# A change to a kernel

A Trainium2 kernel in Tile for eight cores. Each change is traced through the code before it is run; then its result is given, and at the end why.

## The reference

~~~python
import numpy as np
import jax
import jax.numpy as jnp
def _softmax(x, axis=-1):
    return jax.nn.softmax(x, axis=axis)
def _gelu(x):
    return jax.nn.gelu(x, approximate=True)
def _silu(x):
    return jax.nn.silu(x)
def _sigmoid(x):
    return jax.nn.sigmoid(x)
def _layernorm(x, axis=-1, eps=1e-05):
    m = jnp.mean(x, axis=axis, keepdims=True)
    v = jnp.var(x, axis=axis, keepdims=True)
    return (x - m) / jnp.sqrt(v + eps)
def _scatter_add(tgt, idx, src, axis=0):
    return tgt.at[idx].add(src)
def _segment_sum(src, seg, n):
    return jax.ops.segment_sum(src, seg, n)
kernel_name = 'mk_seq_postln_d1_jaxref_r2_72dee5'
def setup_float32(seed: int=0):
    np.random.seed(seed)
    _w = jnp.asarray
    def _L0_attn_setup():
        import jax, jax.numpy as jnp
        import numpy as np
        D_MODEL = 512
        NUM_HEADS = 16
        B, S = (1, 2048)
        key = jax.random.key(0)
        kx, kq, kk, kv, ko = jax.random.split(key, 5)
        std = (1.0 / D_MODEL) ** 0.5
        def trunc(k):
            return std * jax.random.truncated_normal(k, -3.0, 3.0, (D_MODEL, D_MODEL), dtype=jnp.float32)
        return {'x': jax.random.normal(kx, (B, S, D_MODEL), dtype=jnp.float32), 'W_Q': trunc(kq), 'W_K': trunc(kk), 'W_V': trunc(kv), 'W_O': trunc(ko)}
    _L0_attn_in = _L0_attn_setup()
    def _L0_ffn_setup():
        import jax, jax.numpy as jnp
        import numpy as np
        B, S, D, E = (2, 1024, 512, 8)
        key = jax.random.key(0)
        ks = jax.random.split(key, 5)
        x = jax.random.normal(ks[0], (B, S, D), dtype=jnp.float32)
        router_w = jax.random.normal(ks[1], (E, D), dtype=jnp.float32) * 0.02
        router_b = jnp.zeros((E,), dtype=jnp.float32)
        expert_w = jax.random.normal(ks[2], (E, D, D), dtype=jnp.float32) * 0.02
        expert_b = jnp.zeros((E, D), dtype=jnp.float32)
        return {'x': x, 'router_w': router_w, 'router_b': router_b, 'expert_w': expert_w, 'expert_b': expert_b}
    _L0_ffn_in = _L0_ffn_setup()
    _d = {'L0_attn_x': _L0_attn_in['x'], 'L0_attn_W_Q': _L0_attn_in['W_Q'], 'L0_attn_W_K': _L0_attn_in['W_K'], 'L0_attn_W_V': _L0_attn_in['W_V'], 'L0_attn_W_O': _L0_attn_in['W_O'], 'L0_ffn_router_w': _L0_ffn_in['router_w'], 'L0_ffn_router_b': _L0_ffn_in['router_b'], 'L0_ffn_expert_w': _L0_ffn_in['expert_w'], 'L0_ffn_expert_b': _L0_ffn_in['expert_b']}
    _x0 = _d['L0_attn_x']
    _d['L0_attn_x'] = jax.random.normal(jax.random.fold_in(jax.random.key(0), 1), (8, 1024, 512), dtype=_x0.dtype)
    del _x0
    return _d
def reference_float32(L0_attn_x, L0_attn_W_Q, L0_attn_W_K, L0_attn_W_V, L0_attn_W_O, L0_ffn_router_w, L0_ffn_router_b, L0_ffn_expert_w, L0_ffn_expert_b):
    def _L0_attn_ref(x, W_Q, W_K, W_V, W_O):
        import jax, jax.numpy as jnp
        import numpy as np
        D_MODEL = 512
        NUM_HEADS = 16
        B, S = (1, 2048)
        Bx, Sx, Dm = x.shape
        H = NUM_HEADS
        d_attn = Dm // H
        Q = x @ W_Q.T
        K = x @ W_K.T
        V = x @ W_V.T
        Q = Q.reshape(Bx, Sx, H, d_attn).transpose(0, 2, 1, 3)
        K = K.reshape(Bx, Sx, H, d_attn).transpose(0, 2, 1, 3)
        V = V.reshape(Bx, Sx, H, d_attn).transpose(0, 2, 1, 3)
        scale = 1.0 / jnp.sqrt(jnp.asarray(d_attn, dtype=x.dtype))
        attn = jnp.einsum('bhqd,bhkd->bhqk', Q, K) * scale
        causal = jnp.tril(jnp.ones((Sx, Sx), dtype=bool))
        attn = jnp.where(causal, attn, jnp.asarray(-jnp.inf, dtype=attn.dtype))
        probs = jax.nn.softmax(attn, axis=-1)
        y = jnp.einsum('bhqk,bhkd->bhqd', probs, V)
        y = y.transpose(0, 2, 1, 3).reshape(Bx, Sx, Dm)
        return y @ W_O.T
    def _L0_ffn_ref(x, router_w, router_b, expert_w, expert_b):
        import jax, jax.numpy as jnp
        import numpy as np
        B, S, D, E = (2, 1024, 512, 8)
        logits = jnp.einsum('bsd,ed->bse', x, router_w) + router_b
        probs = jax.nn.softmax(logits, axis=-1)
        weights = jnp.max(probs, axis=-1)
        top1 = jnp.argmax(probs, axis=-1)
        y_all = jnp.einsum('bsd,eod->bseo', x, expert_w) + expert_b
        y = jnp.take_along_axis(y_all, top1[:, :, None, None], axis=2)[:, :, 0, :]
        out = y * weights[:, :, None]
        return out
    x = L0_attn_x
    x = _layernorm(x + _L0_attn_ref(x, L0_attn_W_Q, L0_attn_W_K, L0_attn_W_V, L0_attn_W_O), axis=-1)
    x = _layernorm(x + _L0_ffn_ref(x, L0_ffn_router_w, L0_ffn_router_b, L0_ffn_expert_w, L0_ffn_expert_b), axis=-1)
    return x
_drawn_inputs = setup_float32
def setup_float32(seed=0):
    import zlib
    import numpy as np
    out = dict(_drawn_inputs(seed))
    spreads = {'L0_ffn_router_b': (0.0, 0.1), 'L0_ffn_expert_b': (0.0, 0.347)}
    factors = {}
    for name, (base, spread) in spreads.items():
        noise = np.random.default_rng([zlib.crc32(name.encode()), seed]).standard_normal(out[name].shape)
        drawn = base * np.exp(spread * noise) if base else spread * noise
        out[name] = jnp.asarray(drawn.astype(out[name].dtype))
    for name, factor in factors.items():
        out[name] = (out[name] * factor).astype(out[name].dtype)
    return out
def setup_inputs():
    return {k: jnp.asarray(v).astype(jnp.bfloat16) for k, v in setup_float32(0).items()}
def reference(**inputs):
    out = reference_float32(**{k: v.astype(jnp.float32) for k, v in inputs.items()})
    return jax.tree.map(lambda v: v.astype(jnp.bfloat16), out)
~~~

## The kernel

This version passes the check below.

~~~python
from collections import deque
from contextlib import ExitStack
from concourse import mybir
import concourse.bass as bass
from concourse.libnrt import ArmIdentity
from concourse.replica_groups import get_dma_mask_from_physical
ALL = ("core_a", "core_b", "hbm")
def input_shard_spec():
    return {
        "L0_ffn_expert_w": (ALL, None, None),
    }
GROUPS = [(0, 1, 2, 3), (4, 5)]
GOF = {t: g for g, ts in enumerate(GROUPS) for t in ts}
NGS = [len(ts) + 7 for ts in GROUPS]
NG = max(NGS)
PER = [1.3, 1.3, 1.3, 1.7, 1.8]
FLAG = 6
LO, HI = 1e-15, 1e15
BLOCKS = [(0, 256), (256, 256), (512, 256), (768, 128), (896, 128)]
def tag(f, n):
    f.nm = n
    return f
BY_LOGICAL = {a.logical: a for a in (ArmIdentity(k, n=128) for k in range(128))}
def mask_to_0(arm, r):
    base = arm.logical - arm.logical % 8
    return get_dma_mask_from_physical(int(BY_LOGICAL[base + r]), int(BY_LOGICAL[base]))
def kernel(tc, ins, outs):
    nc = tc.nc
    bf = mybir.dt.bfloat16
    f32 = mybir.dt.float32
    ACT = mybir.ActivationFunctionType
    ALU = mybir.AluOpType
    AX = mybir.AxisListType
    out = outs[0]
    x = ins["L0_attn_x"]
    W = [ins["L0_attn_W_" + c] for c in "QKVO"]
    rw, rb = ins["L0_ffn_router_w"], ins["L0_ffn_router_b"]
    ew, eb = ins["L0_ffn_expert_w"], ins["L0_ffn_expert_b"]
    NT = 8
    groups = [list(range(8))]
    with ExitStack() as st:
        cst = st.enter_context(tc.sbuf_pool(name="cst", bufs=1))
        wk = st.enter_context(tc.sbuf_pool(name="wk", bufs=2))
        pp = st.enter_context(tc.sbuf_pool(name="pp", bufs=3))
        ps_s = st.enter_context(tc.psum_pool(name="ps_s", bufs=5))
        ps_m = st.enter_context(tc.psum_pool(name="ps_m", bufs=3))
        dr = st.enter_context(tc.tile_pool(name="dr", bufs=1, space=bass.MemoryType.DRAM))
        ident = cst.tile([128, 128], bf, name="ident")
        ones = cst.tile([128, 128], bf, name="ones")
        desc = cst.tile([128, 8], f32, name="desc")
        mhalf = cst.tile([128, 1], f32, name="mhalf")
        i32 = mybir.dt.int32
        trii = cst.tile([128, 128], bf, name="trii")
        tri = cst.tile([128, 128], bf, name="tri")
        thr = cst.tile([128, 8, 4], f32, name="thr")
        low = cst.tile([128, 8, 8], f32, name="low")
        tix = cst.tile([128, NG, 8], f32, name="tix")
        ohall = cst.tile([128, NT, 8], bf, name="ohall")
        wall = cst.tile([128, NT], f32, name="wall")
        ohpad = cst.tile([128, 2, 128], bf, name="ohpad")
        ebp = cst.tile([128, 512], bf, name="ebp")
        rbb = cst.tile([128, 8], bf, name="rbb")
        xn = cst.tile([128, NT, 512], bf, name="xn")
        wn = cst.tile([128, 4, 4, 512], bf, name="wn")
        en = cst.tile([128, 4, 512], bf, name="en")
        xv = x.rearrange("b (t p) d -> p b t d", p=128)
        def wv(i):
            return W[i].rearrange("(t p) d -> p t d", p=128)
        nc.scalar.dma_start(out=wn[:, 0], in_=wv(0))
        nc.scalar.dma_start(out=wn[:, 2], in_=wv(2))
        for arm in tc.SwitchCoreId([mybir.EngineType.SP], n=128):
            mine = xv[:, arm.logical % 8]
            nc.sync.dma_start(out=xn[:, 0:2], in_=mine[:, 0:2])
            nc.sync.dma_start(out=wn[:, 1], in_=wv(1))
            nc.sync.dma_start(out=xn[:, 2:NT], in_=mine[:, 2:NT])
        nc.sync.dma_start(out=wn[:, 3], in_=wv(3))
        nc.sync.dma_start(out=en[:], in_=ew[0].rearrange("(t p) d -> p t d", p=128))
        rwn = cst.tile([8, 512], bf, name="rwn")
        nc.sync.dma_start(out=rwn[:], in_=rw[:, :])
        nc.vector.memset(ebp[:], 0.0)
        nc.sync.dma_start(out=ebp[0:8, :], in_=eb[:, :])
        nc.sync.dma_start(out=rbb[:], in_=rb[:].unsqueeze(0).to_broadcast([128, 8]))
        zer = cst.tile([128, 512], bf, name="zer")
        nc.vector.memset(zer[:], 0.0)
        nc.vector.memset(ones[:], 1.0)
        nc.vector.memset(mhalf[:], -0.5)
        nc.gpsimd.affine_select(out=ident[:], in_=ones[:], pattern=[[-1, 128]], compare_op=ALU.is_equal, fill=0.0, base=0, channel_multiplier=1)
        nc.vector.memset(ohpad[:], 0.0)
        nc.gpsimd.affine_select(out=tri[:], in_=ones[:], pattern=[[1, 128]], compare_op=ALU.is_gt, fill=0.0, base=0, channel_multiplier=-1)
        nc.gpsimd.affine_select(out=trii[:], in_=ones[:], pattern=[[1, 128]], compare_op=ALU.is_ge, fill=0.0, base=0, channel_multiplier=-1)
        nc.vector.memset(low[:], 1.0)
        nc.gpsimd.affine_select(out=low[:], in_=low[:], pattern=[[1, 8], [-1, 8]], compare_op=ALU.is_gt, fill=0.0, base=0, channel_multiplier=0)
        nc.gpsimd.iota(thr[:], pattern=[[0, 8], [128, 4]], base=0, channel_multiplier=0, allow_small_or_imprecise_dtypes=True)
        nc.gpsimd.iota(tix[:], pattern=[[1, NG], [0, 8]], base=0, channel_multiplier=0, allow_small_or_imprecise_dtypes=True)
        nc.gpsimd.iota(desc[:], pattern=[[-1, 8]], base=8, channel_multiplier=0, allow_small_or_imprecise_dtypes=True)
        xT = cst.tile([128, 4, 1024], bf, name="xT")
        wT = cst.tile([128, 4, 4, 512], bf, name="wT")
        eT = cst.tile([128, 4, 512], bf, name="eT")
        eTall = cst.tile([128, 8, 2048], bf, name="eTall")
        rwT = cst.tile([128, 4, 8], bf, name="rwT")
        QK = cst.tile([128, 4, 2, 1024], bf, name="QK")
        V = cst.tile([128, NT, 16, 33], bf, name="V")
        nc.vector.memset(V[:, :, :, 32:33], 1.0)
        rcall = cst.tile([128, NT, 16], f32, name="rcall")
        x1 = cst.tile([128, NT, 512], bf, name="x1")
        gat = [dr.tile([8, 128, 512], bf, name=f"gat{t}")[:].rearrange("r p f -> p r f") for t in range(3)]
        gat += [wn[:, 0:2].rearrange("p a b f -> p (a b) f"), wn[:, 2:4].rearrange("p a b f -> p (a b) f")]
        gat += [cst.tile([128, 8, 514 if t == FLAG else 512], bf, name=f"gat{t}")[:] for t in range(5, 8)]
        nc.vector.memset(gat[FLAG][:, :, 512:514], 0.0)
        xs = [dr.tile([n * 128, 512], bf, name=f"xs{g}") for g, n in enumerate(NGS)]
        ys = [dr.tile([n * 128, 512], bf, name=f"ys{g}") for g, n in enumerate(NGS)]
        xg0 = cst.tile([128, NGS[0], 512], bf, name="xg0")
        yg = xn
        sloti = cst.tile([128, NT], i32, name="sloti")
        tei = [cst.tile([128, n], i32, name=f"tei{g}") for g, n in enumerate(NGS)]
        evac = [0]
        def copy_alt(o, i):
            evac[0] += 1
            if evac[0] % 2:
                nc.vector.tensor_copy(o, i)
            else:
                nc.scalar.copy(o, i)
        def transpose4(dst, srcs, cp):
            p = ps_m.tile([128, 4, 128], bf, name="tp", tag="m")
            for j, s in enumerate(srcs):
                nc.tensor.transpose(p[:, j], s, ident[:])
            cp(dst, p[:])
        def do_xT(t, cp):
            transpose4(xT[:, :, t * 128:(t + 1) * 128], [xn[:, t, c * 128:(c + 1) * 128] for c in range(4)], cp)
        def do_wT(i, c, cp):
            transpose4(wT[:, i, c].rearrange("p (t o) -> p t o", t=4), [wn[:, i, t, c * 128:(c + 1) * 128] for t in range(4)], cp)
        def do_qk(hg, t0, n, cp):
            for i0 in range(0, n, 256):
                pq = ps_m.tile([128, 2, 256], f32, name="pq", tag="m")
                ts = slice(t0 + i0, t0 + i0 + 256)
                for i in range(2):
                    for c in range(4):
                        nc.tensor.matmul(pq[:, i], wT[:, i, c, hg * 128:(hg + 1) * 128], xT[:, c, ts], start=c == 0, stop=c == 3)
                cp(QK[:, hg, :, ts], pq[:])
        def do_v(t, cp):
            pv = ps_m.tile([128, 512], f32, name="pv", tag="m")
            for c in range(4):
                nc.tensor.matmul(pv[:], xT[:, c, t * 128:(t + 1) * 128], wT[:, 2, c], start=c == 0, stop=c == 3)
            cp(V[:, t, :, 0:32], pv[:].rearrange("p (h d) -> p h d", h=16))
        vcp = nc.vector.tensor_copy
        order = ExitStack()
        order.enter_context(tc.manual_schedule(engines={mybir.EngineType.PE, mybir.EngineType.SP}))
        for t in range(2):
            do_xT(t, copy_alt)
        for i in range(2):
            for c in range(4):
                do_wT(i, c, copy_alt)
        for hg in range(4):
            do_qk(hg, 0, 256, vcp)
        for c in range(4):
            do_wT(2, c, copy_alt)
        for t in range(2):
            do_v(t, vcp)
        with tc.collective(replica_groups=groups, shared_outs=[eTall[:]] + gat, sems=NT + 1) as cc:
            def expert_bcast():
                inc = cc.remote_dma_broadcast_einops(eTall[:], eT[:].rearrange("p c o -> p (c o)"), remote_sem=cc.sems[NT], repeat="R p f -> S p R f")
                cc.wait_inc(cc.sems[NT], inc, acquire=[eTall[:]])
            def do_eT(c):
                transpose4(eT[:, c].rearrange("p (t o) -> p t o", t=4), [en[:, t, c * 128:(c + 1) * 128] for t in range(4)], vcp)
            def do_rwT():
                p = ps_m.tile([128, 4, 8], bf, name="tpr", tag="m")
                for c in range(4):
                    nc.tensor.transpose(p[:, c], rwn[:, c * 128:(c + 1) * 128], ident[0:8, 0:8])
                vcp(rwT[:], p[:])
            def layernorm(dst, h, on_act=False):
                st6 = wk.tile([128, 6], f32, name="st6")
                mv = wk.tile([128, 2], f32, name="mv")
                rs = wk.tile([128, 1], f32, name="rs")
                nc.vector.bn_stats(st6[:], h)
                nc.vector.bn_aggr(mv[:], st6[:])
                nc.vector.tensor_scalar_add(rs[:], mv[:, 1:2], 1e-5)
                nc.gpsimd.tensor_tensor(rs[:], rs[:], mhalf[:], op=ALU.pow)
                if on_act:
                    nb = wk.tile([128, 1], f32, name="nb")
                    nc.vector.scalar_tensor_tensor(nb[:], mv[:, 0:1], -1.0, rs[:], op0=ALU.mult, op1=ALU.mult)
                    nc.scalar.activation(dst, h, ACT.Identity, bias=nb[:], scale=rs[:])
                else:
                    nc.vector.tensor_scalar(dst, h, mv[:, 0:1], rs[:], op0=ALU.subtract, op1=ALU.mult)
            yns = {}
            state = {"tail": False}
            def post_yT(t):
                yT = wk.tile([128, 4, 128], bf, name="yT")
                transpose4(yT[:], [yns[t][:, c * 128:(c + 1) * 128] for c in range(4)], vcp)
                state[t] = dict(yT=yT)
            def post_o(t):
                yT = state[t]["yT"]
                po = ps_m.tile([128, 512], f32, name="po", tag="m")
                for c in range(4):
                    nc.tensor.matmul(po[:], yT[:, c], wT[:, 3, c], start=c == 0, stop=c == 3)
                h = wk.tile([128, 512], f32, name="h")
                nc.vector.tensor_add(h[:], po[:], xn[:, t])
                layernorm(x1[:, t], h[:])
            def post_x1T(t):
                x1T = wk.tile([128, 4, 128], bf, name="x1T", bufs=3)
                transpose4(x1T[:], [x1[:, t, c * 128:(c + 1) * 128] for c in range(4)], vcp)
                state[t]["x1T"] = x1T
            def post_router(t):
                x1T = state[t]["x1T"]
                pl = ps_m.tile([128, 8], f32, name="pl", tag="m")
                for c in range(4):
                    nc.tensor.matmul(pl[:], x1T[:, c], rwT[:, c], start=c == 0, stop=c == 3)
                lg = wk.tile([128, 8], f32, name="lg")
                lmax = wk.tile([128, 1], f32, name="lmax")
                nlm = wk.tile([128, 1], f32, name="nlm")
                ex = wk.tile([128, 8], f32, name="ex")
                sm = wk.tile([128, 1], f32, name="sm")
                oh = wk.tile([128, 8], f32, name="oh", bufs=3)
                m2 = wk.tile([128, 1], f32, name="m2")
                nc.vector.tensor_add(lg[:], pl[:], rbb[:])
                nc.vector.reduce_max(lmax[:], lg[:], axis=AX.X)
                nc.vector.tensor_scalar_mul(nlm[:], lmax[:], -1.0)
                nc.scalar.activation(ex[:], lg[:], ACT.Exp, bias=nlm[:], accum_out=sm[:])
                nc.vector.scalar_tensor_tensor(oh[:], lg[:], lmax[:], desc[:], op0=ALU.is_ge, op1=ALU.mult)
                nc.vector.reduce_max(m2[:], oh[:], axis=AX.X)
                if t in GOF:
                    nc.vector.tensor_scalar(ohall[:, t], oh[:], m2[:], None, op0=ALU.is_equal)
                else:
                    nc.vector.tensor_scalar(oh[:], oh[:], m2[:], None, op0=ALU.is_equal)
                nc.vector.reciprocal(wall[:, t:t + 1], sm[:])
                state[t].update(oh=oh)
            def post_ohT(t):
                op = ohpad[:, t % 2]
                nc.vector.tensor_copy(op[:, 0:8], ohall[:, t] if t in GOF else state[t]["oh"][:])
                pt = ps_m.tile([128, 128], bf, name="pt", tag="m")
                nc.tensor.transpose(pt[:], op, ident[:])
                ohT = wk.tile([128, 128], bf, name="ohT", bufs=8)
                vcp(ohT[:], pt[:])
                state[t]["ohT"] = ohT
            def post_bias(t, dense=False):
                ohT = state[t]["ohT"]
                pb = ps_s.tile([128, 512], f32, name="s") if state["tail"] else ps_m.tile([128, 512], f32, name="pb", tag="m")
                nc.tensor.matmul(pb[:], ohT[:], ebp[:], start=True, stop=dense or t not in GOF)
                if t in GOF and not dense:
                    nc.tensor.matmul(pb[:], ident[:], yg[:, t], start=False, stop=True)
                    state[t]["acc"] = pb
                else:
                    acc = wk.tile([128, 512], f32, name="acc", bufs=1)
                    vcp(acc[:], pb[:])
                    state[t]["acc"] = acc
            def post_expert(t, e):
                x1T, acc, oh = state[t]["x1T"], state[t]["acc"], state[t]["oh"]
                pe = ps_s.tile([128, 512], f32, name="s") if t == 7 else ps_m.tile([128, 512], f32, name="pe", tag="m")
                for c in range(4):
                    nc.tensor.matmul(pe[:], x1T[:, c], eTall[:, e, c * 512:(c + 1) * 512], start=c == 0, stop=c == 3)
                nc.vector.scalar_tensor_tensor(acc[:], pe[:], oh[:, e:e + 1], acc[:], op0=ALU.mult, op1=ALU.add)
            def unsafe_rows(ot):
                ok = wk.tile([128, 128], bf, name="ok", bufs=1)
                cn = wk.tile([128, 1], f32, name="cn", bufs=1)
                rc = rcall[:].rearrange("p t h -> p (t h)")
                nc.vector.tensor_scalar(ok[:], rc, LO, None, op0=ALU.is_ge)
                nc.vector.scalar_tensor_tensor(ok[:], rc, HI, ok[:], op0=ALU.is_le, op1=ALU.mult)
                nc.vector.tensor_reduce(cn[:], ok[:], axis=AX.X, op=ALU.add)
                nc.vector.tensor_scalar(ot[:, 512:514], cn[:].to_broadcast([128, 2]), -1.0, 128.0, op0=ALU.mult, op1=ALU.add)
            def any_unsafe():
                fs = wk.tile([128, 1], f32, name="fs", bufs=1)
                fb = wk.tile([128, 1], bf, name="fb", bufs=1)
                fi = wk.tile([128, 1], i32, name="fi", bufs=1)
                nc.vector.tensor_reduce(fs[:], gat[FLAG][:, 1:8, 512], axis=AX.X, op=ALU.add)
                nc.vector.tensor_add(fb[:], fs[:], state["ot", FLAG][:, 512:513])
                pf = ps_m.tile([128, 1], f32, name="pf", tag="m")
                nc.tensor.matmul(pf[:], ones[:], fb[:], start=True, stop=True)
                vcp(fi[:], pf[:])
                return nc.values_load(fi[0:1, 0:1], min_val=0, max_val=1 << 20, skip_runtime_bounds_check_because="a sum of at most 131072 counts")
            def safe_attention(t):
                yns[t] = wk.tile([128, 512], bf, name="yn", bufs=4)
                PT = xT[:, 0:1].rearrange("p a (k q) -> p (a k) q", q=128)
                n = (t + 1) * 128
                sc = float(32 ** -0.5)
                for h in range(16):
                    r, hg = h % 4 * 32, h // 4
                    mx = wk.tile([128, 2], f32, name="mx", bufs=1)
                    nb = wk.tile([128, 1], f32, name="nbs", bufs=1)
                    rc = wk.tile([128, 1], f32, name="rc", bufs=1)
                    P = pp.tile([128, 4, 512], bf, name="P")
                    hs = []
                    for i, c0 in enumerate(range(0, n, 512)):
                        w = min(512, n - c0)
                        s = ps_s.tile([128, 512], f32, name="s")
                        nc.tensor.matmul(s[:, 0:w], QK[r:r + 32, hg, 0, t * 128:t * 128 + 128], QK[r:r + 32, hg, 1, c0:c0 + w], start=True, stop=True, tile_position=(r, 0))
                        hh = wk.tile([128, 512], f32, name="h")
                        vcp(hh[:, 0:w], s[:, 0:w])
                        if c0 + w == n:
                            v = hh[:, w - 128:w]
                            nc.gpsimd.affine_select(out=v, in_=v, pattern=[[-1, 128]], compare_op=ALU.is_ge, fill=-3.0e38, base=0, channel_multiplier=1)
                        nc.vector.reduce_max(mx[:, i:i + 1], hh[:, 0:w], axis=AX.X)
                        hs.append((i, w, hh))
                    if len(hs) == 2:
                        nc.vector.tensor_tensor(mx[:, 0:1], mx[:, 0:1], mx[:, 1:2], op=ALU.max)
                    nc.vector.tensor_scalar_mul(nb[:], mx[:, 0:1], -sc)
                    for i, w, hh in hs:
                        nc.scalar.activation(P[:, i, 0:w], hh[:, 0:w], ACT.Exp, bias=nb[:], scale=sc)
                    for k0 in range(0, t + 1, 4):
                        m = min(4, t + 1 - k0)
                        p = ps_m.tile([128, 4, 128], bf, name="tp", tag="m")
                        for k in range(m):
                            nc.tensor.transpose(p[:, k], P[:, k0 // 4, k * 128:k * 128 + 128], ident[:])
                        vcp(PT[:, k0:k0 + m], p[:, 0:m])
                    y = ps_m.tile([128, 33], f32, name="y", tag="m")
                    for k in range(t + 1):
                        nc.tensor.matmul(y[:], PT[:, k], V[:, k, h], start=k == 0, stop=k == t)
                    nc.vector.reciprocal(rc[:], y[:, 32:33])
                    nc.vector.tensor_scalar(yns[t][:, h * 32:h * 32 + 32], y[:, 0:32], rc[:], None, op0=ALU.mult)
            def safe_path():
                with tc.For_i(0, 8) as b:
                    nc.sync.dma_start(out=xn[:], in_=xv[:, bass.ds(b, 1)].rearrange("p b t d -> p (b t) d"))
                    for t in range(NT):
                        do_xT(t, vcp)
                    for hg in range(4):
                        do_qk(hg, 0, 1024, vcp)
                    for t in range(NT):
                        do_v(t, vcp)
                    for t in range(NT):
                        safe_attention(t)
                        post_yT(t)
                        post_o(t)
                        post_x1T(t)
                        post_router(t)
                        if t in GOF:
                            vcp(state[t]["oh"][:], ohall[:, t])
                        post_ohT(t)
                        post_bias(t, True)
                        for e in range(8):
                            post_expert(t, e)
                        ot = wk.tile([128, 512], bf, name="ot", bufs=3)
                        h2 = wk.tile([128, 512], f32, name="h")
                        nc.vector.scalar_tensor_tensor(h2[:], state[t]["acc"][:], wall[:, t:t + 1], x1[:, t], op0=ALU.mult, op1=ALU.add)
                        layernorm(ot[:], h2[:])
                        nc.sync.dma_start(out=out[bass.ds(b, 1), t * 128:t * 128 + 128, :].rearrange("b p d -> (b p) d"), in_=ot[:])
            def post_final(t):
                if t == FLAG:
                    ot = cst.tile([128, 514], bf, name="otf")
                    unsafe_rows(ot)
                else:
                    ot = wk.tile([128, 512], bf, name="ot", bufs=3)
                text = ot[:, 0:512]
                h2 = wk.tile([128, 512], f32, name="h")
                nc.vector.scalar_tensor_tensor(h2[:], state[t]["acc"][:], wall[:, t:t + 1], x1[:, t], op0=ALU.mult, op1=ALU.add)
                layernorm(text, h2[:], state["tail"])
                for arm in tc.SwitchCoreId([mybir.EngineType.Pool], n=128):
                    r = arm.logical % 8
                    if r == 0:
                        cc.wait_inc(cc.sems[t], sum(mask_to_0(arm, k).bit_count() for k in range(1, 8)), acquire=[gat[t][:, 1:8]])
                    else:
                        to = BY_LOGICAL[arm.logical - r]
                        cc.remote_dma(gat[t][:, r], ot[:], remote_sem=cc.sems[t], pid=to.pa.pnc, routing_id=arm.pa.rid, dma_engine_mask=mask_to_0(arm, r))
                state["ot", t] = ot
            def post_store(t):
                for arm in tc.SwitchCoreId([mybir.EngineType.SP], n=128):
                    if arm.logical % 8 == 0:
                        nc.sync.dma_start(out=out[0, t * 128:t * 128 + 128, :], in_=state["ot", t][:, 0:512])
                        nc.sync.dma_start(out=out[1:8, t * 128:t * 128 + 128, :].rearrange("r p f -> p r f"), in_=gat[t][:, 1:8, 0:512])
            def dispatch(g):
                ts = GROUPS[g]
                n, ng = len(ts), NGS[g]
                a, b = ts[0], ts[-1] + 1
                cum = ps_m.tile([128, n + 1, 8], f32, name="cum", tag="m")
                for t in range(n + 1):
                    if t < n:
                        nc.tensor.matmul(cum[:, t], tri[:], ohall[:, a + t], start=t == 0, stop=True, skip_group_check=True)
                    for u in range(t):
                        nc.tensor.matmul(cum[:, t], ones[:], ohall[:, a + u], start=False, stop=t == n and u == n - 1, skip_group_check=True)
                cnt = wk.tile([128, 8, 4], f32, name="cnt", bufs=1)
                T = wk.tile([128, 8], f32, name="T", bufs=1)
                S8 = wk.tile([128, 8, 8], f32, name="S8", bufs=1)
                S = wk.tile([128, 8], f32, name="S", bufs=1)
                En = wk.tile([128, 8], f32, name="En", bufs=1)
                S128 = wk.tile([128, 8], f32, name="S128", bufs=1)
                sl = wk.tile([128, 4, 8], f32, name="sl", bufs=1)
                slot = wk.tile([128, 4], f32, name="slot", bufs=1)
                ti = wk.tile([128, NG, 8], f32, name="ti", bufs=1)
                te = wk.tile([128, NG], f32, name="te", bufs=1)
                nc.vector.tensor_tensor(cnt[:], cum[:, n].unsqueeze(2).to_broadcast([128, 8, 4]), thr[:], op=ALU.is_gt)
                nc.vector.tensor_reduce(T[:], cnt[:], axis=AX.X, op=ALU.add)
                nc.vector.tensor_tensor(S8[:], T[:].unsqueeze(1).to_broadcast([128, 8, 8]), low[:], op=ALU.mult)
                nc.vector.tensor_reduce(S[:], S8[:], axis=AX.X, op=ALU.add)
                nc.vector.tensor_scalar_mul(S128[:], S[:], 128.0)
                nc.vector.tensor_tensor(sl[:, 0:n], cum[:, 0:n], S128[:].unsqueeze(1).to_broadcast([128, n, 8]), op=ALU.add)
                nc.vector.tensor_tensor(sl[:, 0:n], sl[:, 0:n], ohall[:, a:b], op=ALU.mult)
                nc.vector.tensor_reduce(slot[:, 0:n], sl[:, 0:n], axis=AX.X, op=ALU.add)
                nc.vector.tensor_scalar_min(sloti[:, a:b], slot[:, 0:n], float(ng * 128 - 1))
                sc = []
                for t in ts:
                    i = nc.gpsimd.indirect_dma_start(out=xs[g][:, :], out_offset=bass.IndirectOffsetOnAxis(ap=sloti[:, t:t + 1], axis=0), in_=x1[:, t], in_offset=None)
                    for k in sc:
                        tc.declare_no_dep(i.ins, k.ins, reason="the scatters write distinct rows")
                    sc.append(i)
                state["sc", g] = sc
                nc.vector.tensor_add(En[:], S[:], T[:])
                nc.vector.tensor_tensor(ti[:, 0:ng], En[:].unsqueeze(1).to_broadcast([128, ng, 8]), tix[:, 0:ng], op=ALU.is_le)
                nc.vector.tensor_reduce(te[:, 0:ng], ti[:, 0:ng], axis=AX.X, op=ALU.add)
                nc.vector.tensor_scalar_min(te[:, 0:ng], te[:, 0:ng], 7.0)
                nc.vector.tensor_copy(tei[g][:], te[:, 0:ng])
            def gload(g):
                ng = NGS[g]
                parts = [(xg0[:, 0:2], 0, 2), (xg0[:, 2:6], 2, 6), (xg0[:, 6:ng], 6, ng)] if g == 0 else [(xT[:].rearrange("p a (b f) -> p (a b) f", f=512), 0, 8), (en[:], 8, ng)]
                for buf, a, b in parts:
                    ld = nc.sync.dma_start(out=buf[:, 0:b - a], in_=xs[g][a * 128:b * 128, :].rearrange("(i p) d -> p i d", p=128))
                    for k in state["sc", g]:
                        tc.add_manual_dep(ld.ins, k.ins.name, mybir.DependencyInfo(mybir.DependencyClass.Sync, mybir.DependencyReason.DATA), reason="reads the scattered rows")
                    for i in range(a, b):
                        state["xg", g, i] = buf[:, i - a]
            def greg(g, i):
                state["reg", g, i] = nc.values_load(
                    tei[g][0:1, i:i + 1], engines=(mybir.EngineType.PE,), min_val=0, max_val=7,
                    skip_runtime_bounds_check_because="a count of expert ends clamped to 7")
            def gx(g, i):
                xgT = wk.tile([128, 4, 128], bf, name="xgT", bufs=2)
                transpose4(xgT[:], [state["xg", g, i][:, c * 128:(c + 1) * 128] for c in range(4)], nc.scalar.copy if state["tail"] else vcp)
                state["g", g, i] = xgT
            def gm(g, i):
                xgT = state["g", g, i]
                r = state["reg", g, i]
                pe = ps_m.tile([128, 512], f32, name="pe", tag="m")
                for c in range(4):
                    nc.tensor.matmul(pe[:], xgT[:, c], eTall[:, bass.ds(r, 1), c * 512:(c + 1) * 512].rearrange("p a f -> p (a f)"), start=c == 0, stop=c == 3)
                ysb = wk.tile([128, 512], bf, name="ysb", bufs=8)
                nc.scalar.copy(ysb[:], pe[:])
                nc.gpsimd.dma_start(out=ys[g][i * 128:(i + 1) * 128, :], in_=ysb[:])
            def combine(g):
                for t in GROUPS[g]:
                    nc.gpsimd.indirect_dma_start(out=yg[:, t], out_offset=None, in_=ys[g][:, :], in_offset=bass.IndirectOffsetOnAxis(ap=sloti[:, t:t + 1], axis=0))
            def zero_xs():
                for g, n in enumerate(NGS):
                    nc.sync.dma_start(out=xs[g][:, :].rearrange("(i p) d -> p i d", p=128), in_=zer[:].unsqueeze(1).to_broadcast([128, n, 512]))
            def item(cost, f, *a):
                return cost, tag(lambda: f(*a), f.__name__+str(a[:2]))
            done = set()
            def proj(f, *a):
                f(*a)
                done.add((f, *a[:2]))
            def l_proj(q0):
                t = q0 // 128
                return ([item(0.3, proj, do_xT, t, vcp), item(0.3, proj, do_xT, t + 1, vcp), item(1.05, proj, do_qk, 0, q0, 256, vcp),
                         item(1.05, proj, do_v, t, vcp), item(1.05, proj, do_v, t + 1, vcp)]
                        + [item(1.05, proj, do_qk, hg, q0, 256, copy_alt if q0 < 768 else vcp) for hg in range(1, 4)])
            def need(*key):
                while key not in done:
                    c, f = fill.popleft()
                    f(); print("LOG", bi, hg, round(clk[0],1), c, getattr(f,"nm",""))
                    clk[0] += c
            def chain_of(q0, nq, *end):
                ts = range(q0 // 128, (q0 + nq) // 128)
                return ([[item(0.3, post_yT, t) for t in ts], [item(1.05, post_o, t) for t in ts]] + ([[]] if nq > 128 else [])
                        + [[item(0.3, post_x1T, t) for t in ts], [item(0.2, post_router, t) for t in ts], [item(0.07, post_ohT, t) for t in ts] + list(end)])
            def l_group(g):
                r = [item(0.3, gx, g, 0)]
                for i in range(NGS[g]):
                    if i + 1 < NGS[g]:
                        r.append(item(0.3, gx, g, i + 1))
                    if i + 4 < NGS[g]:
                        r.append(item(0.1, greg, g, i + 4))
                    r.append(item(1.05, gm, g, i))
                return r
            def l_out(ts):
                r = []
                for t in ts:
                    r.append(item(0.35, post_bias, t))
                    if t not in GOF:
                        r += [item(1.05, post_expert, t, e) for e in range(8)]
                    r.append(item(0, post_final, t))
                    r.append(item(0, post_store, t))
                return r
            chain = deque()
            fill = deque()
            lazy = []
            clk = [0.0]
            def lazily(delay, items):
                lazy.extend((clk[0] + delay, c, f) for c, f in items)
            def consume(budget, stage=True):
                todo = deque(chain.popleft() if stage and chain else ())
                while todo or budget > 0:
                    late = next((v for v in lazy if v[0] <= clk[0]), None)
                    if todo:
                        c, f = todo.popleft()
                    elif fill:
                        c, f = fill.popleft()
                    elif late:
                        lazy.remove(late)
                        _, c, f = late
                    else:
                        return
                    f(); print("LOG", bi, hg, round(clk[0],1), c, getattr(f,"nm",""))
                    budget -= c
                    clk[0] += c
            def start(g):
                dispatch(g)
                gload(g)
                lazily(6, [item(0.1, greg, g, i) for i in range(4)])
                lazily(12, l_group(g) + [item(0, finish, g)])
            def finish(g):
                combine(g)
                lazy[0:0] = [(clk[0] + 7, c, f) for c, f in l_out(GROUPS[g])]
            def av(q0, nq, hg, yp, kts, Ps, last):
                nkt, nqt = (q0 + nq) // 128, nq // 128
                for kt in kts:
                    if kt > 1:
                        need(do_v, kt, vcp)
                for i, kt in enumerate(kts):
                    o0 = max(0, kt * 128 - q0)
                    for h in range(4):
                        for a in range(o0 // 128, nqt):
                            nc.tensor.matmul(yp[:, a, h], Ps[:, h, i * nq + a * 128 - o0:i * nq + a * 128 - o0 + 128], V[:, kt, hg * 4 + h],
                                             start=kt == 0 and h == 0 and a == 0, stop=kt == nkt - 1 or (a == 0 and nqt == 2 and kt == nkt - 2), skip_group_check=True)
                if last:
                    t0 = q0 // 128
                    rc = rcall[:, t0:t0 + nqt, hg * 4:hg * 4 + 4].unsqueeze(3)
                    nc.vector.reciprocal(rc, yp[:, :, :, 32:33])
                    for a in range(nqt):
                        nc.vector.tensor_tensor(yns[t0 + a][:, hg * 128:(hg + 1) * 128].rearrange("p (h d) -> p h d", h=4), yp[:, a, :, 0:32],
                                                rcall[:, t0 + a, hg * 4:hg * 4 + 4].unsqueeze(2).to_broadcast([128, 4, 32]), op=ALU.mult)
            fill.extend(l_proj(256) + [item(0, zero_xs)] + [item(0.3, do_wT, 3, c, vcp) for c in range(4)] + [item(0.3, do_rwT)])
            fill.extend(l_proj(512) + [item(0.3, do_eT, c) for c in range(4)] + [item(0, expert_bcast)] + l_proj(768))
            pend = None
            for bi, (q0, nq) in enumerate(BLOCKS):
                kpu = 512 // nq
                nkt = (q0 + nq) // 128
                nqt = nq // 128
                def after_first(b):
                    end = {1: [item(0.5, start, 0)], 2: [item(0.5, start, 1)]}
                    end.update({b: [item(0, lambda t=t: lazily(0, l_out((t,))))] for b, t in ((3, 6), (4, 7))})
                    stages = chain_of(*BLOCKS[b], *end.get(b, ()))
                    for i, v in enumerate(stages):
                        if i < len(chain):
                            chain[i] = chain[i] + v
                        else:
                            chain.append(v)
                per = PER[bi]
                for a in range(nqt):
                    yns[q0 // 128 + a] = wk.tile([128, 512], bf, name="yn", bufs=4)
                for hg in range(4):
                    yp = None
                    for k0 in range(0, nkt, kpu):
                        kts = list(range(k0, min(nkt, k0 + kpu)))
                        ss = []
                        if q0:
                            need(do_qk, hg, q0 // 256 * 256)
                        for h in range(4):
                            s = ps_s.tile([128, 512], f32, name="s")
                            ss.append(s)
                        n = 0
                        for i, kt in enumerate(kts):
                            o0 = max(0, kt * 128 - q0)
                            n = i * nq + nq - o0
                            for h in range(4):
                                r = h * 32
                                nc.tensor.matmul(ss[h][:, i * nq:n], QK[r:r + 32, hg, 1, kt * 128:(kt + 1) * 128],
                                                 QK[r:r + 32, hg, 0, q0 + o0:q0 + nq], start=True, stop=True, tile_position=(r, 0))
                        Ps = pp.tile([128, 4, 512], bf, name="P")
                        for h in range(4):
                            nc.scalar.activation(Ps[:, h, 0:n], ss[h][:, 0:n], ACT.Exp, scale=float(32 ** -0.5))
                        for i, kt in enumerate(kts):
                            if kt * 128 >= q0:
                                v = Ps[:, :, i * nq:i * nq + 128]
                                if i == 1 and nq == 256:
                                    nc.gpsimd.affine_select(out=v, in_=v, pattern=[[0, 4], [1, 128]], compare_op=ALU.is_ge, fill=0.0, base=0, channel_multiplier=-1)
                                else:
                                    nc.vector.tensor_tensor(v, v, trii[:].unsqueeze(1).to_broadcast([128, 4, 128]), op=ALU.mult)
                        c = clk[0]
                        clk[0] += 1.0
                        consume(per)
                        clk[0] = max(clk[0], c + 2.1)
                        if pend is not None:
                            av(*pend)
                        if bi and hg == 0 and k0 == 0:
                            after_first(bi - 1)
                        if yp is None:
                            yp = ps_m.tile([128, nqt, 4, 33], f32, name="yp", tag="m")
                        pend = (q0, nq, hg, yp, kts, Ps, kts[-1] == nkt - 1)
            av(*pend)
            after_first(4)
            state["tail"] = True
            while chain or lazy:
                c = clk[0]
                consume(2.4)
                clk[0] = max(clk[0], c + 1.0)
            unsafe = any_unsafe()
            order.close()
        with tc.If(unsafe):
            safe_path()
~~~

## The check

Each version is built for the chip and then run in the instruction-level simulator with its race detector on. The run must end, and the outputs must be finite and agree with the reference within bounds. A version can fail by a data race, a semaphore race, a deadlock, NaN or inf, wrong values, a read of memory that it has not written, or a refusal by the build. The simulator fills memory that was never written with NaN and refuses most reads of bytes that still belong to an earlier tile. Tile gives a tile its slot at its first write; tiles of one tag take their slots in the order in which the code first writes them, while other ready work may be reordered; a deadlock over slots is found when the kernel is built.

## Change 1, to the kernel above

~~~diff
--- before.py
+++ after.py
@@ -14,6 +14,7 @@
 NGS = [len(ts) + 7 for ts in GROUPS]
 NG = max(NGS)
 PER = [1.3, 1.3, 1.3, 1.7, 1.8]
+TAIL = [1.0, 4.2, 1.0, 3.2, 1.0, 2.4]
 FLAG = 6
 LO, HI = 1e-15, 1e15
 BLOCKS = [(0, 256), (256, 256), (512, 256), (768, 128), (896, 128)]
@@ -144,7 +145,7 @@
             cp(V[:, t, :, 0:32], pv[:].rearrange("p (h d) -> p h d", h=16))
         vcp = nc.vector.tensor_copy
         order = ExitStack()
-        order.enter_context(tc.manual_schedule(engines={mybir.EngineType.PE, mybir.EngineType.SP}))
+        order.enter_context(tc.manual_schedule(engines={mybir.EngineType.PE, mybir.EngineType.SP, mybir.EngineType.Pool}))
         for t in range(2):
             do_xT(t, copy_alt)
         for i in range(2):
@@ -175,12 +176,14 @@
                 nc.vector.bn_aggr(mv[:], st6[:])
                 nc.vector.tensor_scalar_add(rs[:], mv[:, 1:2], 1e-5)
                 nc.gpsimd.tensor_tensor(rs[:], rs[:], mhalf[:], op=ALU.pow)
+                last = None
                 if on_act:
                     nb = wk.tile([128, 1], f32, name="nb")
-                    nc.vector.scalar_tensor_tensor(nb[:], mv[:, 0:1], -1.0, rs[:], op0=ALU.mult, op1=ALU.mult)
+                    last = nc.vector.scalar_tensor_tensor(nb[:], mv[:, 0:1], -1.0, rs[:], op0=ALU.mult, op1=ALU.mult)
                     nc.scalar.activation(dst, h, ACT.Identity, bias=nb[:], scale=rs[:])
                 else:
                     nc.vector.tensor_scalar(dst, h, mv[:, 0:1], rs[:], op0=ALU.subtract, op1=ALU.mult)
+                return last
             yns = {}
             state = {"tail": False}
             def post_yT(t):
@@ -260,7 +263,8 @@
                 fs = wk.tile([128, 1], f32, name="fs", bufs=1)
                 fb = wk.tile([128, 1], bf, name="fb", bufs=1)
                 fi = wk.tile([128, 1], i32, name="fi", bufs=1)
-                nc.vector.tensor_reduce(fs[:], gat[FLAG][:, 1:8, 512], axis=AX.X, op=ALU.add)
+                first = nc.vector.tensor_reduce(fs[:], gat[FLAG][:, 1:8, 512], axis=AX.X, op=ALU.add)
+                tc.add_manual_dep(first.ins, state["ln", 7].ins.name, mybir.DependencyInfo(mybir.DependencyClass.NoSync, mybir.DependencyReason.SCHED_ONLY), reason="not ahead of the last rows")
                 nc.vector.tensor_add(fb[:], fs[:], state["ot", FLAG][:, 512:513])
                 pf = ps_m.tile([128, 1], f32, name="pf", tag="m")
                 nc.tensor.matmul(pf[:], ones[:], fb[:], start=True, stop=True)
@@ -326,7 +330,7 @@
                         post_bias(t, True)
                         for e in range(8):
                             post_expert(t, e)
-                        ot = wk.tile([128, 512], bf, name="ot", bufs=3)
+                        ot = wk.tile([128, 512], bf, name="ot", bufs=1)
                         h2 = wk.tile([128, 512], f32, name="h")
                         nc.vector.scalar_tensor_tensor(h2[:], state[t]["acc"][:], wall[:, t:t + 1], x1[:, t], op0=ALU.mult, op1=ALU.add)
                         layernorm(ot[:], h2[:])
@@ -335,20 +339,25 @@
                 if t == FLAG:
                     ot = cst.tile([128, 514], bf, name="otf")
                     unsafe_rows(ot)
+                    ot = ot[:]
                 else:
-                    ot = wk.tile([128, 512], bf, name="ot", bufs=3)
+                    ot = xn[:, t]
                 text = ot[:, 0:512]
                 h2 = wk.tile([128, 512], f32, name="h")
                 nc.vector.scalar_tensor_tensor(h2[:], state[t]["acc"][:], wall[:, t:t + 1], x1[:, t], op0=ALU.mult, op1=ALU.add)
-                layernorm(text, h2[:], state["tail"])
+                state["ln", t] = layernorm(text, h2[:], state["tail"])
+                state["ot", t] = ot
+                lazily(1.5, [item(0, post_send, t)])
+                lazily(4.0, [item(0, post_store, t)])
+            def post_send(t):
+                ot = state["ot", t]
                 for arm in tc.SwitchCoreId([mybir.EngineType.Pool], n=128):
                     r = arm.logical % 8
                     if r == 0:
                         cc.wait_inc(cc.sems[t], sum(mask_to_0(arm, k).bit_count() for k in range(1, 8)), acquire=[gat[t][:, 1:8]])
                     else:
                         to = BY_LOGICAL[arm.logical - r]
-                        cc.remote_dma(gat[t][:, r], ot[:], remote_sem=cc.sems[t], pid=to.pa.pnc, routing_id=arm.pa.rid, dma_engine_mask=mask_to_0(arm, r))
-                state["ot", t] = ot
+                        cc.remote_dma(gat[t][:, r], ot, remote_sem=cc.sems[t], pid=to.pa.pnc, routing_id=arm.pa.rid, dma_engine_mask=mask_to_0(arm, r))
             def post_store(t):
                 for arm in tc.SwitchCoreId([mybir.EngineType.SP], n=128):
                     if arm.logical % 8 == 0:
@@ -420,7 +429,7 @@
                     nc.tensor.matmul(pe[:], xgT[:, c], eTall[:, bass.ds(r, 1), c * 512:(c + 1) * 512].rearrange("p a f -> p (a f)"), start=c == 0, stop=c == 3)
                 ysb = wk.tile([128, 512], bf, name="ysb", bufs=8)
                 nc.scalar.copy(ysb[:], pe[:])
-                nc.gpsimd.dma_start(out=ys[g][i * 128:(i + 1) * 128, :], in_=ysb[:])
+                nc.sync.dma_start(out=ys[g][i * 128:(i + 1) * 128, :], in_=ysb[:])
             def combine(g):
                 for t in GROUPS[g]:
                     nc.gpsimd.indirect_dma_start(out=yg[:, t], out_offset=None, in_=ys[g][:, :], in_offset=bass.IndirectOffsetOnAxis(ap=sloti[:, t:t + 1], axis=0))
@@ -463,7 +472,6 @@
                     if t not in GOF:
                         r += [item(1.05, post_expert, t, e) for e in range(8)]
                     r.append(item(0, post_final, t))
-                    r.append(item(0, post_store, t))
                 return r
             chain = deque()
             fill = deque()
@@ -493,7 +501,7 @@
                 lazily(6, [item(0.1, greg, g, i) for i in range(4)])
                 lazily(12, l_group(g) + [item(0, finish, g)])
             def finish(g):
-                combine(g)
+                lazily(2.5, [item(0, combine, g)])
                 lazy[0:0] = [(clk[0] + 7, c, f) for c, f in l_out(GROUPS[g])]
             def av(q0, nq, hg, yp, kts, Ps, last):
                 nkt, nqt = (q0 + nq) // 128, nq // 128
@@ -576,7 +584,7 @@
             state["tail"] = True
             while chain or lazy:
                 c = clk[0]
-                consume(2.4)
+                consume(TAIL[5 - len(chain)] if chain else 2.4)
                 clk[0] = max(clk[0], c + 1.0)
             unsafe = any_unsafe()
             order.close()
~~~

### Trace

1. Hunks in order.
 - `TAIL` is added, six budgets for the tail loop.
 - Pool joins `manual_schedule`, so its instructions keep code order.
 - `layernorm` returns the `nb` instruction, or `None`.
 - `any_unsafe` adds a NoSync edge from its first reduce to `state["ln", 7]`.
 - The safe path's `ot` goes to bufs=1.
 - `post_final` writes `xn[:, t]` instead of a `wk` tile (t=6 keeps `otf`), and send and store move to `lazily(1.5, ...)` and `lazily(4.0, ...)`.
 - `post_send` is split off, touching `cc.sems[t]`, `gat[t]` and `ot`.
 - The `ysb` store moves from Pool to SP.
 - `l_out` loses `post_store`.
 - `finish` defers `combine` by 2.5.
 - The tail calls `consume(TAIL[5 - len(chain)] ...)`.

2. TAIL index. The last chain is `chain_of(896, 128)`, which has five stages. Lengths 5..1 give TAIL[0..4]; an empty chain takes 2.4. In range.

3. `state["ln", 7]`. Tile 7's `l_out` is queued from the chain that `after_first(4)` makes, and `state["tail"] = True` follows before any of it is consumed. So `on_act` is true, the value is an instruction, and `any_unsafe` comes after the loop. Closed.

4. Does `post_store(t)` ever come before `post_send(t)`? Both are appended by one `post_final`, send first and with the earlier time. The scan takes the first ready entry, so send precedes store. Both run before `while chain or lazy` ends. Closed.

5. The SP store of `ysb`. It is a plain bf16 SBUF-to-DRAM copy, legal on SP. It stands on SP after `gload(0)` and waits for a ScalarE copy; Tile orders it with the gather that reads `ys`. Closed.

6. `ot = xn[:, t]` with `yg = xn`. Three uses of these bytes must keep an order: `combine` writes `yg[:, t]`, `post_bias` reads it through `nc.tensor.matmul(pb[:], ident[:], yg[:, t], ...)`, `post_final` overwrites it. Tile's dependencies follow code order, so the question is whether the queue emits `combine(0)` before `l_out(GROUPS[0])`. `lazily` does `lazy.extend`, so combine goes to the end with time f+2.5. `lazy[0:0] = ...` puts `l_out` at the front with f+7. The choice is `next((v for v in lazy if v[0] <= clk[0]), None)`: list position decides among ready items. If ready items stand ahead of combine for long enough, `l_out` overtakes it. The clock has to be run.

7. Blocks 0 and 1. Fill costs 23.4 in all. Each step adds 1.0 plus what is consumed, at least 2.1.
 - Block 0, per 1.3: consumed 1.65, 2.1, 2.1, 1.35; clk 2.65, 5.75, 8.85, 11.2.
 - Block 1: consumed 1.5, 1.95, 2.1, 2.1, 1.65, 1.45, 1.49, 1.5; clk ends 32.94. Fill left is 6.3.
 - No `need` pops anything, since each wanted projection is already in `done`.

8. Block 2, 12 steps (nkt=6, kpu=2). Steps 1-5 end at 36.04, 38.69, 41.79, 44.89, 47.54, and fill is empty. Step 6 ends at 49.64. Step 7 runs 0.14 of `post_ohT` and then `start(0)` at 50.78: gregs at 56.78, `l_group(0)` at 62.78. Step 7 ends at 51.74; steps 8-12 end at 62.24, the gregs being taken in step 10.

9. Block 3, per 1.7, 8 steps. `l_group(0)` has 11 `gm`.
 - Step 1: gx0, gx1, greg, gm0 = 1.75, clk 64.99; then `after_first(2)`.
 - Step 2: 0.6 + gx2, greg, gm1; 68.04. Step 3: 2.1; 71.14.
 - Step 4: gx3, greg, gm2, gx4; 73.89. Step 5: 0.6 + greg, gm3; 76.64.
 - Step 6: 0.4 + gx5, greg, gm4; 79.49.
 - Step 7: 0.14, `start(1)` at 80.63, so gregs of group 1 at 86.63 and `l_group(1)` at 92.63; then gx6, greg, gm5; 82.58.
 - Step 8: gx7, greg, gm6, gx8; 85.33.

10. Block 4, per 1.8.
 - Step 1: gm7, gx9, gm8; 88.73. Then `after_first(3)`, stages 0.3, 1.05, 0.3, 0.2, 0.07.
 - Step 2: 0.3, gx10, gm9, gm10; 92.43.
 - Step 3: clk 93.43, `post_o(6)` 1.05, clk 94.48, budget 0.75. The first ready entry is `finish(0)`, so f=94.48: combine(0) at 96.98 at the end of the list, `l_out` of tiles 0-3 at 101.48 at the front. Between them lie four gregs (86.63), all of `l_group(1)` (92.63, already ready) and `finish(1)`. The rest of the step takes the gregs, gx(1,0), gx(1,1); clk 95.48.
 - Step 4: clk 96.48, 0.3, then greg, gm(1,0), gx2, greg; clk 98.33. Combine(0) became ready at 96.98 but stands behind `l_group(1)`.
 - Step 5: clk 99.33, 0.2, then gm(1,1), gx3, greg, gm(1,2); clk 102.03.
 - Step 6: clk 103.03, 0.07. Now 101.48 <= clk, and the front entry is `post_bias(0)`. It is emitted while combine(0) is still queued.

11. Does anything rescue the order? `l_group(1)` costs 9*1.35 + 0.5 = 12.65, and about 5 has been taken by step 6, so combine(0) is not near its turn even if the clock above is off by a unit. Bringing combine(0) forward would need `l_group(1)` to become ready later than 96.98; it was ready at 92.63, and is consumed in list order. The matmul therefore adds `xn[:, 0]`, the original x row loaded by the first SP DMAs, where the routed expert output should be.

12. What follows on the same bytes? `post_final(0)` puts its result into `xn[:, 0]`. `post_send(0)` is appended after combine(0) in the list, and both are ready by the time `l_group(1)` has drained, so combine(0) comes first and overwrites the result with gathered expert rows; the send and the store then ship those. Every row of tiles 0-3 is replaced by un-normalised expert output. Tile's tracked dependencies follow this emitted order, so the accesses are ordered and the values finite: x is loaded and `ys[0]` is fully written before `finish(0)`. Not a race and not an unwritten read.

13. Could a hang come first? On core 0 Pool waits on `cc.sems[t]`; the other cores' sends wait on nothing from core 0 after the early broadcast. Group 1's scatters were emitted at `start(1)`, ahead of any send. Each tile's `pb` PSUM is read in the `post_final` emitted right after it, so the slot frees. The Trainium skill says GpSimd, ACT and DVE queues are strict FIFO (TensorE page), and the emitted Pool order shows no cycle. Pool's `pow`, gathers and sends touch only SBUF and DRAM. Closed.

14. Weighing. The overtaking of combine(0) by `l_out` is fixed by the Python queue at build time, so it holds on every schedule and every core. No build or space fault shows: the `ot` tag shrinks from three slots to one. The run should end with finite but wrong rows for tiles 0-3.

Verdict before the run: it gives wrong values (chance of passing: 4 in 100).

### Result

The version gave wrong values.

~~~text
AssertionError: relative error 9.134874e-01 > 2e-2
assert 0.913487387622378 < 0.02
~~~

## Trying a fix

Steps 6, 10 and 12 found it: `lazily(2.5, [item(0, combine, g)])` leaves the gather behind `l_out`, giving error 9.134874e-01 against 2e-2 (0.9135 against 0.02 in the assert). The repair must keep the 2.5 delay and list `combine` ahead of `l_out`, in `finish`.

~~~diff
--- before.py
+++ after.py
@@ -502,6 +502,5 @@
                 lazily(12, l_group(g) + [item(0, finish, g)])
             def finish(g):
-                lazily(2.5, [item(0, combine, g)])
-                lazy[0:0] = [(clk[0] + 7, c, f) for c, f in l_out(GROUPS[g])]
+                lazy[0:0] = [(clk[0] + 2.5, *item(0, combine, g))] + [(clk[0] + 7, c, f) for c, f in l_out(GROUPS[g])]
             def av(q0, nq, hg, yp, kts, Ps, last):
                 nkt, nqt = (q0 + nq) // 128, nq // 128
~~~

`combine` now stands before its group's `l_out` and is ready earlier, so the scan must emit it first for both groups. `post_bias` then reads gathered rows, and `post_final` overwrites them only afterwards. No tile or byte is added. The remaining risk is Pool's fixed order, with a gather waiting earlier for the SP stores of `ys`; those stores are already emitted, so no cycle appears. A second, hidden fault in the moved sends is less likely. Chance of passing: 88 in 100.

The patched version passed the check.

The run confirms the order of `combine` and `l_out` for both groups, with values inside the bounds; the patched version was not run on a chip. The patch cures the fault and gives up no part of the change: the 2.5 delay, the moved sends and stores and the fixed Pool order all stay. No run tested those other hunks alone, so none of them is proven separately.

## Why change 1 failed

The rule that decides is in the code of `consume`: `next((v for v in lazy if v[0] <= clk[0]), None)` takes the first ready entry by list position, so a due time decides only when an entry may be taken, not its place among the entries that are ready. Before the change, `finish` called `combine(g)` directly, ahead of queueing `l_out`, which protected these rows. The emitted program is itself wrong, so a chip should give wrong rows too (not run).

The trace in hindsight. Steps 10 to 12 decided it, and their clock recounts correctly: 94.48, 96.98, 101.48, then `post_bias(0)` in step 6 of block 4.

The count of wrong rows in step 14, "finite but wrong rows for tiles 0-3", is too small. `combine(1)` stands behind tile 6's `l_out`, which is 8.75 units of work, while `l_out` of tiles 4 and 5 is ready 7 after `finish(1)`. So by this count tiles 0-5 are hit; the message gives one error for the whole output and does not tell them apart.

Step 13 says "On core 0 Pool waits on `cc.sems[t]`". The plain `cc.wait_inc` executes nothing and holds no engine; core 0's later accesses of `gat[t][:, 1:8]` wait for the count. Its finding of no hang stands. Its "Each tile's `pb` PSUM is read in the `post_final`" holds for tiles 0-5 only; for tiles 6 and 7 `post_bias` itself copies it out with `vcp(acc[:], pb[:])`, so that slot frees as well.

To carry over. When a direct call that writes a buffer becomes a deferred item, check that the queue's selection rule, here list position among ready entries, still emits it before the readers and overwriters of those bytes; a smaller delay alone does not ensure it.
